# A change to a kernel

A Trainium2 kernel in raw Bass. Each change is traced through the code before it is run; then its result is given, and at the end why.

## The inputs

From the reference program:

~~~python
kernel_name = 'mk_prb_d2_jaxref_r8_d7b606'
~~~

The reference program's inputs, by name, type and shape:

~~~text
L0_attn_x: float32 [16, 512, 128]
L0_attn_wq: float32 [128, 128]
L0_attn_bq: float32 [128]
L0_attn_wk: float32 [32, 128]
L0_attn_bk: float32 [32]
L0_attn_wv: float32 [32, 128]
L0_attn_bv: float32 [32]
L0_attn_wo: float32 [128, 128]
L0_attn_bo: float32 [128]
L0_ffn_norm1_w: float32 [128]
L0_ffn_norm2_w: float32 [128]
L0_ffn_Wq: float32 [128, 128]
L0_ffn_Wdkv: float32 [64, 128]
L0_ffn_Wuk: float32 [128, 64]
L0_ffn_Wuv: float32 [128, 64]
L0_ffn_Wo: float32 [128, 128]
L0_ffn_ln_g: float32 [64]
L0_ffn_ln_b: float32 [64]
L0_ffn_gate_w: float32 [4, 128]
L0_ffn_gate_b: float32 [4]
L0_ffn_W1: float32 [4, 512, 128]
L0_ffn_b1: float32 [4, 512]
L0_ffn_W2: float32 [4, 128, 512]
L0_ffn_b2: float32 [4, 128]
L1_attn_Wq: float32 [128, 128]
L1_attn_bq: float32 [128]
L1_attn_Wk: float32 [128, 8]
L1_attn_bk: float32 [8]
L1_attn_Wv: float32 [128, 8]
L1_attn_bv: float32 [8]
L1_attn_Wo: float32 [128, 128]
L1_attn_bo: float32 [128]
L1_ffn_w_gate: int32 [384, 128]
L1_ffn_w_up: int32 [384, 128]
L1_ffn_w_down: int32 [128, 384]
~~~

## The kernel

This version passes the check below. Parts that the changes do not touch are left out, as marked.

~~~python
from contextlib import ExitStack
import numpy as np
import concourse.bass as bass
from concourse import mybir
F32 = mybir.dt.float32
BF16 = mybir.dt.bfloat16
F32R = mybir.dt.float32r
I32 = mybir.dt.int32
U32 = mybir.dt.uint32
ALU = mybir.AluOpType
ACT = mybir.ActivationFunctionType
AX = mybir.AxisListType
P = 128
BATCH, SEQ, D = 16, 512, 128
TILES = SEQ // P
HEADS, HD = 16, 8
GROUP = 4
GROUPS = HEADS // GROUP
# ... lines 19 to 21 left out
VHEADS = {"M": HEADS, "A": 4, "B": 2}
# ... lines 23 to 27 left out
MOE_ROWS = MOE_TILES * P
# ... lines 29 to 36 left out
_at = 0
for _n, _w in (("before", P), ("ones", P), ("counts", EXPERTS * TILES), ("below", EXPERTS * EXPERTS),
               ("places", MOE_TILES * (EXPERTS - 1))):
    CCOLS[_n] = (_at, _at + _w)
    _at += _w
CN = _at
ROUTE = 12
TILE_EXPERTS, ROWS_OF = 8, 12
FF1 = 384
FCH = FF1 // P
SCALE = float(HD) ** -0.5
PARTS = 3
PRODUCTS = PARTS * PARTS
ROWS1 = PRODUCTS * HD
SHIFT = ROWS1
ROWS2 = SHIFT + 2
TILE = 32
KCH = {"M": D, "A": KV0 * HD, "B": HD}
LOWEST = -3.0e38
MASKED = -1.0e30
WCOLS = {}
_at = 0
for _n, _w in (("a_wq", 128), ("a_wk", KCH["A"]), ("a_wv", 32), ("a_wo", 128),
               ("m_wq", 128), ("m_wqs", 128), ("m_wdkv", LATENT), ("m_wo", 128), ("gate", EXPERTS),
               ("b_wq", 128), ("b_wk", KCH["B"]), ("b_wv", HD), ("b_wo", 128)):
    WCOLS[_n] = (_at, _at + _w)
    _at += _w
WN = _at
VCOLS = {n: i for i, n in enumerate(("a_bq", "a_bk", "norm1", "norm2", "ln_g", "ln_b", "b_bq", "b_bk"))}
VN = len(VCOLS)
RCOLS = {}
_at = 0
for _n, _w in (("a_bv", 32), ("a_bo", 128), ("gate_b", EXPERTS), ("b_bv", HD), ("b_bo", 128)):
    RCOLS[_n] = (_at, _at + _w)
    _at += _w
RN = _at
PERIOD = 12
START = {"M": 3.0, "A": 7.0, "B": 23.0}
BANKS, NPV = 7, 1
LEAD = 1.0
CAUSAL_UNITS = 10
UNITS2 = {"M": CAUSAL_UNITS, "A": 16, "B": 16}
CLUSTERS = {"M": ((0, 4), (4, 8), (8, 10)), "A": ((0, 4), (4, 8), (8, 12), (12, 16)),
            "B": ((0, 4), (4, 8), (8, 12), (12, 16))}
T = dict(x_load=-0.923, x_norm=-0.285, res0=1.007, x_scaled=0.579, turn_xr=0.81, m_q=1.076, split_mq=1.25,
         m_lat=0.943, m_latn=1.53, m_lat_turn=1.55, m_k=1.724, split_mk=1.75, m_v=1.813, turn_xn=2.283, a_q=2.538,
         split_aq=2.701, a_k=2.963, a_v=3.374, split_ak=3.654, pack=0.241, pack_a=1.414, nms=1.16, nmT=1.422,
         lag=1.986, pv_M=3.114, pv=3.265, out_copy=1.188, out_turn=0.125, o_turn=0.162, o_proj=0.382, x2_norm=0.352,
         e0=13.621, x2_scaled=-0.575, turn_r2=-0.382, gate=-0.318, ranks=0.157, route=0.15, route_step=0.027,
         scatter=0.75, xp_in=1.58, xp_turn=2.341, weights=1.141, wgap=0.383, wnext=0.2, up=2.917, step=0.245,
         later=0.194, y_out=0.239, gather=0.618, moe_added=1.279, down=0.03, b0=0.17, x1_scaled=0.177, res1=0.561,
         turn_x1=0.459, b_q=0.641, split_bq=0.281, b_k=0.974, split_bk=0.332, b_v=1.83, ff=1.199, ff_down=0.346)
LATE = {
    "SP": dict(shift_turn=0.351, y_out=0.132, xp_in=0.028, pack=0.082, weights=0.029, x_load=0.013),
    "PE": dict(m_v=-0.035, o_proj=-0.027, m_lat_turn=0.123, b_v=-0.027, ranks=-0.104, a_q=-0.077, turn=-0.047,
               down=0.015, out_turn=0.036),
    "DVE": dict(o_proj=0.024, x1_scaled=0.015, x_scaled=-0.121, x2_norm=0.203, down=-0.031, out_turn=0.131,
               route=-0.039, m_q=0.001, x_norm=0.039, moe_added=0.074, b_v=-0.004),
    "ACT": dict(turn=-0.053, out_copy=-0.081, x_scaled=0.01, shift_turn=0.017, up=-0.013),
# ... lines 96 to 101 stand in the diff
        out.append((t + LEAD, len(out), name, args))
    def split(t, s):
        put(t, "split", s)
        for r in range(PRODUCTS):
            put(t + T["pack_a" if s[0] == "a" else "pack"] + 0.06 * r, "pack", s, r)
    for name in ("x_load", "x_norm", "x_scaled", "m_q", "m_lat", "m_latn", "m_lat_turn", "m_k", "m_v", "a_q", "a_k", "a_v"):
        put(T[name], name)
    put(T["res0"], "res0_start")
    for what in ("xr", "xn"):
        put(T[f"turn_{what}"], "turn", what)
    for s in ("mq", "mk", "aq", "ak"):
        split(T[f"split_{s}"], s)
    for a in "MAB":
# ... lines 115 to 121 stand in the diff
            for u in range(n):
                put(s + T["lag"] + g + (u + 0.5) / n, "score_exp", a, g, u)
            for r, (_, last) in enumerate(CLUSTERS[a]):
                late = T["pv_M" if a == "M" else "pv"] * n / 16
                put(s + T["lag"] + g + (last - 0.5 + late) / n, "probs_v", a, g, r)
            e = s + T["lag"] + g + T["out_copy"]
            if g % 2:
                put(e, "out_copy", a, g // 2)
                put(e + T["out_turn"], "out_turn", a, g // 2)
        e += T["out_turn"] + T["o_turn"]
        put(e, "o_turn", a)
        put(e + T["o_proj"], "o_proj", a)
        if a == "M":
            put(e + T["o_proj"] + T["x2_norm"], "x2_norm")
    e0, step = T["e0"], T["step"]
    put(e0 + T["x2_scaled"], "x2_scaled")
    put(e0 + T["turn_r2"], "turn", "r2")
    put(e0 + T["gate"], "gate")
    put(e0 + T["ranks"], "ranks")
    for k in range(ROUTE):
        put(e0 + T["route"] + T["route_step"] * k, "route", k)
    for t in range(TILES):
        put(e0 + T["scatter"] + 0.07 * t, "scatter", t)
    put(e0 + T["xp_in"], "xp_in")
    for half in range(2):
        put(e0 + T["xp_turn"] + 0.1 * half, "xp_turn", half)
    for j in range(MOE_TILES):
        t = e0 + T["up"] + step * j
        put(t, "up", j)
        put(t + T["later"], "down", j)
        if j < WSLOTS:
            put(e0 + T["weights"] + T["wgap"] * 2 * j, "weights", j)
        if j + WSLOTS < MOE_TILES:
            put(t + T["later"] + T["wnext"], "weights", j + WSLOTS)
    t += T["later"]
    for half in range(2):
        put(t + T["y_out"] - (1 - half) * 3 * step, "y_out", half)
    for half in range(TILES):
        put(t + T["gather"] + 0.07 * half, "gather", half)
    put(t + T["moe_added"], "moe_added")
    t += T["moe_added"]
    b0 = t + T["b0"]
    put(b0, "x1_norm")
    put(b0 + T["x1_scaled"], "x1_scaled")
    put(b0 + T["res1"], "res1_start")
    put(b0 + T["turn_x1"], "turn", "x1")
    for name in ("b_q", "b_k", "b_v"):
        put(b0 + T[name], name)
    for s in ("bq", "bk"):
        split(b0 + T[f"b_{s[1]}"] + T[f"split_{s}"], s)
    for c in range(FCH):
        put(b0 + T["ff"] + 0.02 * c, "ff_up", c)
    put(b0 + T["ff"] + T["ff_down"], "ff_down")
    return out
def ordered(late={}):
    rows = ((t + late.get(name, 0.0), order, name, args) for t, order, name, args in stages())
    return sorted((t % PERIOD, order, name, args, int(t // PERIOD)) for t, order, name, args in rows)
def spare_users(name, *args):
    a, g = (args + (None, None))[:2]
    return {
# ... lines 182 to 186 left out
        "o_proj": [({"M": "x2_ready", "A": "gqa_added", "B": "y_ready"}.get(a), 1)],
# ... lines 188 to 193 left out
    }.get(name, [])
LAST = 2
def kernel_program(nc, x, w_all, w_lat, v_all, r_all, consts, wx, xq, yq, wi_up, wi_down, rope, out):
    table = ordered()
    assert max(row[4] for row in table) == LAST
    kh = {"M": HEADS, "A": KV0, "B": 1}
    nc.disable_value_cache = True
    ctx = ExitStack()
    with ctx:
        def sb(name, shape, dt=F32):
# ... lines 204 to 211 left out
        row = sb("row", [P, RN])
# ... lines 213 to 216 left out
        rot = sb("rot", [P, 2, SEQ])
        ident = sb("ident", [P, P])
        identb = sb("identb", [P, P], BF16)
        mask = sb("mask", [P, SEQ])
# ... lines 221 to 232 left out
        xnT = sb("xnT", [P, SEQ])
        xrT = sb("xrT", [P, SEQ])
        res0 = sb("res0", [P, TILES, D])
        x2 = sb("x2", [P, TILES, D])
        r2T = sb("r2T", [P, SEQ])
        acc = sb("acc", [P, TILES, D])
        x1T = sb("x1T", [P, SEQ])
        x1_parts = sb("x1_parts", [P, 2, SEQ], F32R)
# ... lines 241 to 243 left out
        latT = sb("latT", [P, SEQ])
# ... lines 245 to 247 left out
        rope_s = sb("rope_s", [P, SEQ])
        full = {s: sb(f"full_{s}", [P, SEQ]) for s in "qk"}
        rest = sb("rest", [P, SEQ])
        parts = {s: sb(f"parts_{s}", [P, PARTS, SEQ], BF16) for s in "qk"}
        qp = {a: sb(f"qp_{a}", [P, HEADS, SEQ], BF16) for a in "MBA"}
        kp = {a: sb(f"kp_{a}", [P, kh[a], SEQ], BF16) for a in "MBA"}
        vv = {a: sb(f"vv_{a}", [P, TILES, VHEADS[a], VW]) for a in "MBA"}
        mx = sb("mx", [P, 2, 16])
        minus = sb("minus", [2, SEQ], BF16)
        nms = sb("nms", [P, 2, 2, GROUP, TILES], BF16)
        nmT = sb("nmT", [32, 2, P], BF16)
        NPR = 8
        probs = sb("probs", [P, NPR, SEQ])
        osb = sb("osb", [P, 2, SEQ])
        rc = sb("rc", [P, 2, 32])
        otok = sb("otok", [P, SEQ])
        oT = sb("oT", [P, SEQ])
# ... lines 265 to 286 left out
        hf = sb("hf", [P, FCH, SEQ])
        th = sb("th", [P, SEQ])[:]
        wi = hf[:].rearrange("p c n -> p (c n)").bitcast(I32)
        bank = [pb(f"bank_{i}") for i in range(BANKS)]
        s1 = s2 = misc = bank
        pv = [pb(f"pv_{i}") for i in range(NPV)]
        sig, PER = {}, {}
# ... lines 294 to 302 left out
                ("mq_ps", 2), ("mk_ps", 2), ("rope_dve", 4), ("mq_full", 1), ("mk_full", 1),
                ("lat_ps", 1), ("lat_copied", 1), ("lat_bn", 1), ("lat_stats", 1), ("lat_rstd", 2),
                ("latn_ready", 1), ("latT_ps", 1), ("latT_ready", 1), ("mv_ps", 1), ("mv_ready", 1),
                ("a_ps", 3), ("aq_full", 1), ("ak_full", 1), ("av_ready", 1),
                ("b_ps", 3), ("bq_full", 1), ("bk_full", 1), ("bv_ready", 1),
                ("x2_ready", 1), ("x2_bn", 1), ("x2_stats", 1), ("x2_rstd", 4), ("r2_ready", 1),
                ("gate_ps", 1), ("logits", 1), ("top", 1), ("ties", 1), ("one_hot", 7), ("acc_base", 1),
                ("ranks_ps", 1), ("route", ROUTE), ("r2_out", 16 * TILES), ("xp_loaded", 16), ("xpT_ps", 2), ("xpT_ready", 2),
                ("up_ps", MOE_TILES), ("hid_act", MOE_TILES // 2), ("hid_dve", (MOE_TILES + 1) // 2),
                ("down_ps", MOE_TILES), ("ys", MOE_TILES), ("y_out", 32), ("moe_in", 16 * TILES), ("acc_dve", 1),
                ("gqa_added", 1), ("x1_bn", 1), ("x1_stats", 1), ("x1_rstd", 2), ("x1n_ready", 1), ("res1_ready", 1),
                ("ff_ps", 2 * FCH), ("tanh_done", FCH), ("ff_gate", FCH), ("ff_hid", FCH), ("ffd_ps", 1),
                ("res_b", 1),
                ("y_ready", 1), ("y_stored", 16)):
            declare(name, per)
        for slot in range(WSLOTS):
            declare(f"weights_{slot}", 16 * len(range(slot, MOE_TILES, WSLOTS)))
        for s in ("mq", "mk", "aq", "ak", "bq", "bk"):
            declare(f"{s}_split", 4)
            declare(f"{s}_packed", 16 * PRODUCTS)
        for a in "MBA":
            declare(f"{a}_s1_ps", 64)
            declare(f"{a}_s1_read", 64)
            declare(f"{a}_nms", 2 * GROUPS)
            declare(f"{a}_nmT_ps", GROUPS)
            declare(f"{a}_nmT", GROUPS)
            declare(f"{a}_shift", 16 * GROUPS)
            declare(f"{a}_s2_ps", GROUPS * UNITS2[a])
            declare(f"{a}_exp", GROUPS * UNITS2[a])
            declare(f"{a}_pv", GROUPS * len(CLUSTERS[a]))
            declare(f"{a}_osb", TWOS)
            declare(f"{a}_rc", TWOS)
            declare(f"{a}_otok", TWOS)
            declare(f"{a}_oT", 1)
            declare(f"{a}_o_ps", 1)
        class At:
            def __init__(self, i, o):
                self.i, self.o = i, o
                self.first = i == o
            @property
            def prev(self):
                return At(self.i, self.o + 1)
        def total(b, name, k=None):
            per = PER[name]
            return (b.i - b.o) * per + (per if k is None else k)
        def last_user(b, turn, key, name, k):
            was = turn.get(key)
            turn[key] = (name, k, b.i - b.o)
            if was is None:
                return []
            n, kk, batch = was
            return [(sig[n], batch * PER[n] + kk)]
        def walk(steps, table=table):
            for i in range(BATCH + LAST):
                for _, _, name, args, o in table:
                    if name in steps and 0 <= i - o < BATCH:
                        steps[name](At(i, o), *args)
        SPARE, SLOT, BANK, BANK2 = {}, {}, {}, {}
        for _, _, name, args, _ in table:
# ... lines 362 to 368 stand in the diff
        block = ctx.enter_context(nc.Block())
        def wc(name):
            return w[:, WCOLS[name][0]:WCOLS[name][1]]
        def rowv(name):
            return row[:, RCOLS[name][0]:RCOLS[name][1]]
        def vcol(name, n=P, k=0):
            return vec[0:n, VCOLS[name] + k:VCOLS[name] + k + 1]
        def const(name):
            return cst[:, CCOLS[name][0]:CCOLS[name][1]]
        def expert(j, name):
            return wxs[:, j % WSLOTS, XCOLS[name][0]:XCOLS[name][1]]
        def spread(ap, n):
            return ap.unsqueeze(2).broadcast_to([ap.shape[0], ap.shape[1], n])
        def four(ap):
            return ap.rearrange("p (t d) -> p t d", t=TILES)
        def causal_parts(u):
            kind, h = divmod(u, GROUP)
            if kind == 0:
                return [(h, 0, 0, 512)]
            if kind == 1:
                return [(h, 1, 0, 384), (h, 3, 384, 128)]
            return [(h, 2, 0, 256), (h + 2, 2, 256, 256)]
        def unit_parts(a, u):
            return causal_parts(u) if a == "M" else [(u % GROUP, u // GROUP, 0, SEQ)]
        def last_in_head(a, u, c):
            return c == (2 if a == "M" else TILES - 1)
        KHEAD = {"M": lambda h: h, "A": lambda h: h // (HEADS // KV0), "B": lambda h: 0}
        VHEAD = {"M": lambda h: h, "A": lambda h: h // (HEADS // KV0), "B": lambda h: h // GROUP % 2}
        def q_rows(a, h, rows):
            return qp[a][0:rows, h, :]
        def k_rows(a, h, rows):
            return kp[a][0:rows, KHEAD[a](h), :]
        @block.sync
        def _(sp):
            sp.dma_start(xs[:], x[0].rearrange("(t p) d -> p t d", p=P)).then_inc(sig["x_loaded"], 16)
            for dst, src in ((w, w_all), (wl, w_lat), (vec, v_all), (rot, rope)):
                sp.dma_start(dst[:], src).then_inc(ld_w, 16)
            sp.dma_start(row[:], r_all.partition_broadcast(P)).then_inc(ld_w, 16)
            def load_rest():
                sp.wait_ge(setup_pool, 1)
                for a in "MAB":
                    sp.dma_start(kp[a][SHIFT:ROWS2], minus[:].unsqueeze(1).broadcast_to([2, kh[a], SEQ])) \
                        .then_inc(minus_set, 16)
                sp.dma_start(cst[:], consts).then_inc(ld_const, 16)
                for at in (0, MOE_TILES - TILES):
                    sp.dma_start(rows(xq)[:, at:at + TILES, :], latT[:].rearrange("p (t d) -> p t d", t=TILES)) \
                        .then_inc(ld_zero, 16)
                    sp.wait_ge(ld_zero, 16 * (1 + bool(at)))
                sp.dma_start(wi[:, 0:2 * FF1], wi_up).then_inc(ld_int, 16)
                sp.dma_start(wi[:, 2 * FF1:3 * FF1], wi_down).then_inc(ld_int, 16)
            turn_weights = {}
            def rows(ap):
                return ap.rearrange("(t p) d -> p t d", p=P)
            def xp_in(b):
                sp.wait_ge(sig["r2_out"], total(b, "r2_out"))
                if not b.first:
                    sp.wait_ge(sig["y_out"], total(b.prev, "y_out"))
                sp.dma_start(xp[:], rows(xq)).then_inc(sig["xp_loaded"], 16)
            def weights(b, j):
# ... lines 428 to 430 left out
                for s_last, value in last_user(b, turn_weights, slot, "ys", j + 1):
# ... lines 432 to 449 left out
            def shift_turn(b, a, g):
# ... lines 451 to 454 left out
                sp.dma_start(qp[a][SHIFT:ROWS2, GROUP * g:GROUP * g + GROUP, :], nmT[:, g % 2, :]) \
                    .then_inc(sig[f"{a}_shift"], 16)
            def pack(b, s, r):
# ... lines 458 to 466 left out
                if is_q:
                    dst, src = qp[a][r:ROWS1:PRODUCTS], parts["q"][:, r // PARTS, :]
                else:
                    dst, src = kp[a][r:ROWS1:PRODUCTS], parts["k"][0:KCH[a], r % PARTS, :]
# ... lines 471 to 480 left out
        def _(pe):
# ... lines 482 to 484 left out
            turn_bank, turn_pv = {}, {}
            def misc_bank(b, name, k):
                m = SPARE[name, k]
                for s_last, value in last_user(b, turn_bank, m, name, k):
                    pe.wait_ge(s_last, value)
                return misc[m]
            def in_columns(dst, lhsT, rhs, start=True, stop=True):
                for at in range(0, lhsT.shape[1], TILE):
                    n = min(TILE, lhsT.shape[1] - at)
                    ins = pe.matmul(dst[at:at + n], lhsT[:, at:at + n], rhs, start=start, stop=stop,
                                    tile_position=(0, at))
                return ins
            def turns4(dst, src, name):
                for t in range(TILES):
                    ins = pe.transpose(dst[:, P * t:P * t + P], src[:, t, :], ident[:])
                ins.then_inc(sig[name], 1)
            def turn(b, what):
                src, ready, done = {"xr": (factored, "xr_ready", "xr_T"), "xn": (xn, "xn_ready", "xn_T"),
                                    "r2": (factored, "r2_ready", "r2_T"), "x1": (factored, "x1n_ready", "x1_T")}[what]
                m = misc_bank(b, done, 1)
                pe.wait_ge(sig[ready], total(b, ready))
                turns4(m, src, "turned_" + what)
            def dense(m, n, lhsT, rhs, name):
                in_columns(m[0:n, :], lhsT, rhs).then_inc(sig[name], 1)
            def m_q(b):
                pe.wait_ge(sig["xr_T"], total(b, "xr_T"))
                for j, wn in enumerate(("m_wq", "m_wqs")):
                    dense(misc_bank(b, "rope_dve", 1 + j), P, wc(wn), xrT[:], "mq_ps")
            def m_lat(b):
                pe.wait_ge(sig["xr_T"], total(b, "xr_T"))
                m = misc_bank(b, "lat_copied", 1)
                for t in range(TILES):
                    ins = in_columns(m[:, LATENT * t:LATENT * t + LATENT], xrT[:, P * t:P * t + P], wc("m_wdkv"))
                ins.then_inc(sig["lat_ps"], 1)
            def m_lat_turn(b):
                m = misc_bank(b, "latT_ready", 1)
                pe.wait_ge(sig["latn_ready"], total(b, "latn_ready"))
                for t in range(TILES):
                    ins = pe.transpose(m[0:LATENT, P * t:P * t + P], latn[:, t, :], ident[:])
                ins.then_inc(sig["latT_ps"], 1)
            def m_k(b):
                pe.wait_ge(sig["latT_ready"], total(b, "latT_ready"))
                for j in range(2):
                    dense(misc_bank(b, "rope_dve", 3 + j), P, wl[:, P * j:P * j + P], latT[:], "mk_ps")
            def values(b, src, weight, width, done, name):
                m = misc_bank(b, done, 1)
                for t in range(TILES):
                    ins = in_columns(m[:, width * t:width * t + width], src[:, P * t:P * t + P], weight)
                ins.then_inc(sig[name], 1)
            def m_v(b):
                values(b, latT, wl[:, 2 * P:3 * P], P, "mv_ready", "mv_ps")
            def a_q(b):
                pe.wait_ge(sig["xn_T"], total(b, "xn_T"))
                dense(misc_bank(b, "aq_full", 1), P, wc("a_wq"), xnT[:], "a_ps")
            def a_k(b):
                dense(misc_bank(b, "ak_full", 1), KCH["A"], wc("a_wk"), xnT[:], "a_ps")
            def a_v(b):
                values(b, xnT, wc("a_wv"), KV0 * HD, "av_ready", "a_ps")
            def b_q(b):
                pe.wait_ge(sig["x1_T"], total(b, "x1_T"))
                dense(misc_bank(b, "bq_full", 1), P, wc("b_wq"), x1T[:], "b_ps")
            def b_k(b):
                dense(misc_bank(b, "bk_full", 1), KCH["B"], wc("b_wk"), x1T[:], "b_ps")
            def b_v(b):
                values(b, x1T, wc("b_wv"), HD, "bv_ready", "b_ps")
            def score_max(b, a, g, u):
                n = 16 * g + u
                if n == 0:
                    low = a.lower()
                    pe.wait_ge(sig[f"{low}q_packed"], total(b, f"{low}q_packed"))
# ... lines 555 to 563 stand in the diff
                pe.wait_ge(sig[f"{a}_nms"], total(b, f"{a}_nms", 2 * g + 2))
                pe.transpose(m[:].bitcast(BF16)[0:32, 0:P], nms[:, g % 2].rearrange("p s j t -> p (s j t)"), identb[:]) \
                    .then_inc(sig[f"{a}_nmT_ps"], 1)
            def score_exp(b, a, g, u):
                n = UNITS2[a] * g + u
                if u == 0:
                    pe.wait_ge(sig[f"{a}_shift"], total(b, f"{a}_shift", 16 * (g + 1)))
                for s_last, value in last_user(b, turn_bank, BANK2[a, g, u], f"{a}_exp", n + 1):
                    pe.wait_ge(s_last, value)
                for part, (hh, c, col, q) in enumerate(unit_parts(a, u)):
                    h = GROUP * g + hh
                    scores = s2[BANK2[a, g, u]][:, col:col + q]
                    ins = in_columns(scores, k_rows(a, h, ROWS2)[:, P * c:P * c + P], q_rows(a, h, ROWS2)[:, SEQ - q:SEQ],
                                     part == 0, a != "M")
                if a == "M":
                    cols = [col for _, _, col, _ in unit_parts(a, u)]
                    if len(cols) == 1:
                        ins = in_columns(s2[BANK2[a, g, u]][:, 0:P], identb[:], late_keys[:], False, True)
                    else:
                        blocks = s2[BANK2[a, g, u]][:].rearrange("p (b n) -> p b n", n=P)[:, 0:cols[1] // P + 1:cols[1] // P]
                        ins = in_columns(blocks, identb[:], late_keys[:].unsqueeze(1).broadcast_to([P, 2, P]), False, True)
                ins.then_inc(sig[f"{a}_s2_ps"], 1)
            def probs_v(b, a, g, r):
                first, end = CLUSTERS[a][r]
                probabilities = f"{a}_exp"
                pe.wait_ge(sig[probabilities], total(b, probabilities, UNITS2[a] * g + end))
                if g == 0 and r == 0:
                    values_in = f"{a.lower()}v_ready"
                    pe.wait_ge(sig[values_in], total(b, values_in))
                if r == 0 and g % 2 == 0:
                    for s_last, value in last_user(b, turn_pv, 0, f"{a}_osb", g // 2 + 1):
                        pe.wait_ge(s_last, value)
                parts = [(u, *part) for u in range(first, end) for part in unit_parts(a, u)]
                for u, hh, c, col, q in sorted(parts, key=lambda part: (part[2], part[1])):
                    ins = pe.matmul(pv[0][32 * hh:32 * hh + VW, SEQ - q:SEQ],
                                    vv[a][:, c, VHEAD[a](GROUP * g + hh), :], probs[:, SLOT[a, g, u], col:col + q],
                                    start=(c == 0 and g % 2 == 0), stop=(last_in_head(a, u, c) and g % 2 == 1),
                                    tile_position=(0, 32 * hh))
                ins.then_inc(sig[f"{a}_pv"], 1)
            def o_proj(b, a):
                m = misc_bank(b, {"M": "x2_ready", "A": "gqa_added", "B": "y_ready"}[a], 1)
                pe.wait_ge(sig[f"{a}_oT"], total(b, f"{a}_oT"))
                for t in range(TILES):
                    ins = in_columns(m[:, P * t:P * t + P], oT[:, P * t:P * t + P], wc(f"{a.lower()}_wo"))
                ins.then_inc(sig[f"{a}_o_ps"], 1)
            def gate(b):
                m = misc_bank(b, "logits", 1)
                pe.wait_ge(sig["r2_T"], total(b, "r2_T"))
                for t in range(TILES):
                    ins = in_columns(m[:, EXPERTS * t:EXPERTS * t + EXPERTS], r2T[:, P * t:P * t + P], wc("gate"))
                ins.then_inc(sig["gate_ps"], 1)
            def ranks(b):
                if b.first:
                    pe.wait_ge(ld_const, 16)
                m = misc_bank(b, "route", 1)
                pe.wait_ge(sig["one_hot"], total(b, "one_hot"))
                chosen = oneh[:].rearrange("p t e -> p (t e)")
                n = TILES * EXPERTS
                in_columns(m[:, 0:n], const("before"), chosen, True, False)
                for t in range(1, TILES):
                    in_columns(m[:, EXPERTS * t:n], const("ones"), chosen[:, 0:n - EXPERTS * t], False, t == TILES - 1)
                for t in range(TILES):
                    ins = in_columns(m[:, n:n + EXPERTS], const("ones"), chosen[:, EXPERTS * t:EXPERTS * t + EXPERTS],
# ... lines 627 to 634 left out
            def up(b, j):
# ... lines 636 to 639 left out
                for c in range(HCH):
                    ins = in_columns(m[:, P * c:P * c + P], expert(j, "w1")[:, P * c:P * c + P],
                                     xpT[:, P * j:P * j + P])
                ins.then_inc(sig["up_ps"], 1)
            def down(b, j):
# ... lines 645 to 647 left out
                for c in range(HCH):
                    ins = in_columns(m[:, 0:D], hid[:, j % HSLOTS, c, :], expert(j, "w2")[:, D * c:D * c + D],
# ... lines 650 to 661 left out
            def ff_down(b):
                m = misc_bank(b, "res_b", 1)
                pe.wait_ge(sig["ff_hid"], total(b, "ff_hid"))
                for t in range(TILES):
                    for c in range(FCH):
                        ins = in_columns(m[:, P * t:P * t + P], hf[:, c, P * t:P * t + P], wd[:, c, :],
                                         c == 0, c == FCH - 1)
                ins.then_inc(sig["ffd_ps"], 1)
            steps = dict(turn=turn, m_q=m_q, m_lat=m_lat, m_lat_turn=m_lat_turn, m_k=m_k, m_v=m_v,
                         a_q=a_q, a_k=a_k, a_v=a_v, b_q=b_q, b_k=b_k, b_v=b_v, score_max=score_max,
# ... lines 672 to 674 left out
        def _(v):
# ... lines 676 to 700 left out
            def x_scaled(b):
# ... lines 702 to 709 left out
                last_user(b, turn_factored, 0, "turned_xr", 1)
            def x2_scaled(b):
                last_user(b, turn_factored, 0, "r2_out", 16 * TILES)
            def x1_scaled(b):
                v.wait_ge(sig["x1_rstd"], total(b, "x1_rstd"))
                for s_last, value in last_user(b, turn_factored, 0, "turned_x1", 1):
                    v.wait_ge(s_last, value)
                normed(factored, acc, l1mv, sq1[:, 1], "x1n_ready")
            def rope_mul(b, s, first, factor):
                for s_last, value in last_user(b, turn_full, s[1], f"{s}_split", 4):
                    v.wait_ge(s_last, value)
                for j, dst in enumerate((full[s[1]], rope_s)):
                    v.wait_ge(sig[f"{s}_ps"], total(b, f"{s}_ps", j + 1))
                    if j:
                        for s_last, value in last_user(b, turn_full, "rope_s", f"{s}_full", 1):
                            v.wait_ge(s_last, value)
                    v.scalar_tensor_tensor(out=dst[:], in0=misc[SPARE["rope_dve", first + j]][:],
                                                  scalar=factor, in1=rot[:, j, :], op0=ALU.mult, op1=ALU.mult) \
                                                      .then_inc(sig["rope_dve"], 1)
            def m_q(b):
                rope_mul(b, "mq", 1, SCALE)
            def m_k(b):
                rope_mul(b, "mk", 3, 1.0)
            def m_lat(b):
                v.wait_ge(sig["lat_ps"], total(b, "lat_ps"))
                if not b.first:
                    v.wait_ge(sig["latn_ready"], total(b.prev, "latn_ready"))
                v.tensor_copy(lat[:].rearrange("p t n -> p (t n)"),
                                     misc[SPARE["lat_copied", 1]][:, 0:TILES * LATENT]).then_inc(sig["lat_copied"], 1)
                v.wait_ge(sig["lat_copied"], total(b, "lat_copied"))
                if not b.first:
                    v.wait_ge(sig["lat_rstd"], total(b.prev, "lat_rstd"))
                stats(b, lat, lbn, lmv, "lat_bn", "lat_stats")
            def m_latn(b):
                v.wait_ge(sig["lat_rstd"], total(b, "lat_rstd"))
                if not b.first:
                    v.wait_ge(sig["latT_ps"], total(b.prev, "latT_ps"))
                normed(latn, lat, lmv, lsq[:, 1], "latn_ready")
            def m_lat_turn(b):
                v.wait_ge(sig["latT_ps"], total(b, "latT_ps"))
                if not b.first:
                    v.wait_ge(sig["mv_ps"], total(b.prev, "mv_ps"))
                if b.first:
                    v.wait_ge(ld_zero, 16 * 2)
                v.tensor_scalar(latT[0:LATENT, :], misc[SPARE["latT_ready", 1]][0:LATENT, :],
                                       vcol("ln_g", LATENT), vcol("ln_b", LATENT), ALU.mult, ALU.add) \
                                           .then_inc(sig["latT_ready"], 1)
            def written_by_act(b, s):
                last_user(b, turn_full, s[1], f"{s}_split", 4)
            def value(b, a, ps, bias, done):
                n = kh[a]
                v.wait_ge(sig[ps], total(b, ps, 3))
                if b.first:
                    v.wait_ge(setup_pool, 2)
                else:
                    v.wait_ge(sig[f"{a}_pv"], total(b.prev, f"{a}_pv"))
                src = misc[SPARE[done, 1]][:, 0:TILES * n * HD].rearrange("p (t h d) -> p t h d", t=TILES, d=HD)
                halves = [(vv[a][:, :, odd:VHEADS[a]:2, VHALF * odd:VHALF * odd + HD], slice(odd if n > 1 else 0, n, 2))
                          for odd in range(2)]
                bv = rowv(bias).rearrange("p (h d) -> p h d", d=HD).unsqueeze(1).broadcast_to([P, TILES, n, HD])
                for dst, heads in halves:
                    ins = v.tensor_tensor(dst, src[:, :, heads], bv[:, :, heads], ALU.add)
                ins.then_inc(sig[done], 1)
            def score_max(b, a, g, u):
                n = 16 * g + u
                t, j = u // GROUP, u % GROUP
                at = TILES * j + t
                if u == 0:
                    for s_last, value in last_user(b, turn_mx, g % 2, f"{a}_nms", 2 * g + 2):
                        v.wait_ge(s_last, value)
                if a != "M":
                    v.wait_ge(sig[f"{a}_s1_ps"], total(b, f"{a}_s1_ps", n + 1))
# ... lines 782 to 790 stand in the diff
                for s_last, value in last_user(b, turn_osb, g % 2, f"{a}_otok", g + 1):
                    v.wait_ge(s_last, value)
                v.transpose(osb[:, g % 2, :], pv[0][:]).then_inc(sig[f"{a}_osb"], 1)
            def out_turn(b, a, g):
                v.wait_ge(sig[f"{a}_osb"], total(b, f"{a}_osb", g + 1))
                m = osb[:, g % 2, :].rearrange("p (k h c) -> p k h c", h=2, c=VHALF)
                r = rc[:, g % 2, :].rearrange("p (k h) -> p k h", h=2)
                v.reciprocal(r, m[:, :, :, HD]).then_inc(sig[f"{a}_rc"], 1)
                v.wait_ge(sig[f"{a}_rc"], total(b, f"{a}_rc", g + 1))
                if g == 0:
                    for s_last, value in last_user(b, turn_otok, 0, f"{a}_oT", 1):
                        v.wait_ge(s_last, value)
                dst = otok[:].rearrange("p (k g h d) -> p k g h d", g=TWOS, h=2, d=HD)[:, :, g]
                v.tensor_tensor(dst, m[:, :, :, 0:HD], r.unsqueeze(3).broadcast_to([P, SEQ // TILE, 2, HD]), ALU.mult) \
                    .then_inc(sig[f"{a}_otok"], 1)
            def o_turn(b, a):
                v.wait_ge(sig[f"{a}_otok"], total(b, f"{a}_otok"))
                for s_last, value in last_user(b, turn_oT, 0, f"{a}_o_ps", 1):
                    v.wait_ge(s_last, value)
                v.transpose(oT[:], otok[:]).then_inc(sig[f"{a}_oT"], 1)
            def o_proj(b, a):
                v.wait_ge(sig[f"{a}_o_ps"], total(b, f"{a}_o_ps"))
                if a == "M":
                    if not b.first:
                        v.wait_ge(sig["r2_ready"], total(b.prev, "r2_ready"))
                    if not b.first:
                        v.wait_ge(sig["acc_base"], total(b.prev, "acc_base", 1))
                    m = misc[SPARE["x2_ready", 1]][:]
                    v.tensor_tensor(x2[:], four(m), xn[:], ALU.add).then_inc(sig["x2_ready"], 1)
                if a == "A":
                    v.wait_ge(sig["acc_base"], total(b, "acc_base", 1))
                    m = misc[SPARE["gqa_added", 1]][:]
                    v.tensor_tensor(acc[:], four(m), acc[:], ALU.add).then_inc(sig["gqa_added"], 1)
                if a == "B":
                    v.wait_ge(sig["res_b"], total(b, "res_b"))
                    m = misc[SPARE["y_ready", 1]][:]
                    v.tensor_tensor(res1[:], four(m), res1[:], ALU.add).then_inc(sig["y_ready"], 1)
            def x2_norm(b):
                v.wait_ge(sig["x2_ready"], total(b, "x2_ready"))
                if not b.first:
                    v.wait_ge(sig["x2_rstd"], total(b.prev, "x2_rstd"))
                stats(b, x2, bn[:, 1], mv[:, 1], "x2_bn", "x2_stats")
            def gate(b):
                if b.first:
                    v.wait_ge(ld_int, 16 * 2)
                    v.tensor_scalar(wgu[:], wi[:, 0:2 * FF1], 1.0, None, ALU.mult).then_inc(setup_dve, 1)
                    v.tensor_scalar(wd[:].rearrange("p c d -> p (c d)"), wi[:, 2 * FF1:3 * FF1], 1.0 / 127.0, 0.5 / 127.0 ** 2,
                                    ALU.mult, ALU.mult).then_inc(setup_dve, 1)
                v.wait_ge(sig["gate_ps"], total(b, "gate_ps"))
                if not b.first:
                    v.wait_ge(sig["one_hot"], total(b.prev, "one_hot"))
                m = misc[SPARE["logits", 1]][:, 0:TILES * EXPERTS].rearrange("p (t e) -> p t e", t=TILES)
                v.tensor_tensor(lg[:], m, rowv("gate_b").unsqueeze(1).broadcast_to([P, TILES, EXPERTS]),
                                       ALU.add).then_inc(sig["logits"], 1)
                v.wait_ge(sig["logits"], total(b, "logits"))
                v.tensor_reduce(lmax[:], lg[:], AX.X, ALU.max).then_inc(sig["top"], 1)
                v.wait_ge(sig["top"], total(b, "top"))
                v.tensor_tensor(eq[:], lg[:], spread(lmax[:], EXPERTS), ALU.is_equal).then_inc(sig["ties"], 1)
            def route(b, k):
                if k == 0:
# ... lines 851 to 854 left out
                if k == 0:
                    ins = v.tensor_copy(rk[:], misc[SPARE["route", 1]][:, 0:(TILES + 1) * EXPERTS])
# ... lines 857 to 889 left out
            def up(b, j):
                last = last_user(b, turn_hid, j % HSLOTS, "down_ps", j + 1)
# ... lines 892 to 896 left out
                m = misc[SPARE["hid_dve", j // 2 + 1]]
# ... lines 898 to 901 left out
            def down(b, j):
                v.wait_ge(sig["down_ps"], total(b, "down_ps", j + 1))
                v.tensor_tensor(xp[:, j, :], misc[SPARE["ys", j + 1]][:, 0:D], expert(j, "b2"), ALU.add) \
# ... lines 905 to 914 left out
            def ff_up(b, c):
                v.wait_ge(sig["tanh_done"], total(b, "tanh_done", c + 1))
                v.scalar_tensor_tensor(out=th, in0=th, scalar=1.0, in1=misc[SPARE["ff_gate", c + 1]][:],
# ... lines 918 to 922 left out
                v.tensor_tensor(hf[:, c, :], th, misc[SPARE["ff_hid", c + 1]][:], ALU.mult) \
                    .then_inc(sig["ff_hid"], 1)
            def ff_down(b):
                v.wait_ge(sig["ffd_ps"], total(b, "ffd_ps"))
                v.wait_ge(sig["res1_ready"], total(b, "res1_ready"))
                v.tensor_tensor(res1[:], four(misc[SPARE["res_b", 1]][:]), res1[:], ALU.add).then_inc(sig["res_b"], 1)
            steps = dict(x_norm=x_norm, x_scaled=x_scaled, x1_scaled=x1_scaled, x2_scaled=x2_scaled,
# ... lines 930 to 935 left out
                         score_max=score_max, out_copy=out_copy, out_turn=out_turn, o_turn=o_turn, o_proj=o_proj,
# ... lines 937 to 940 left out
        def _(act):
# ... lines 942 to 951 left out
            def turn(b, what):
# ... lines 953 to 958 left out
                src = misc[SPARE[what + "_T", 1]][:]
# ... lines 960 to 971 left out
            def x_scaled(b):
                act.wait_ge(sig["xn_ready"], total(b, "xn_ready"))
                for s_last, value in last_user(b, turn_factored, 0, "turned_xr", 1):
                    act.wait_ge(s_last, value)
                scaled(xn, sq[:, 6], "xr_ready")
            def x2_scaled(b):
                act.wait_ge(sig["x2_rstd"], total(b, "x2_rstd"))
                for s_last, value in last_user(b, turn_factored, 0, "r2_out", 16 * TILES):
                    act.wait_ge(s_last, value)
                scaled(x2, sq2[:, 3], "r2_ready")
            def x1_scaled(b):
                last_user(b, turn_factored, 0, "turned_x1", 1)
            def m_v(b):
# ... lines 985 to 989 left out
                two = 2 * GROUP
                src = misc[SPARE["mv_ready", 1]][:].rearrange("p (n j d) -> p n j d", j=two, d=HD)
                dst = vv["M"][:].rearrange("p t h c -> p (t h) c").rearrange("p (n j) c -> p n j c", j=two)
                for odd in range(2):
                    heads = slice(GROUP * odd, GROUP * odd + GROUP)
                    ins = act.activation(dst[:, :, heads, VHALF * odd:VHALF * odd + HD], src[:, :, heads, :], ACT.Copy)
                ins.then_inc(sig["mv_ready"], 1)
            def shift_turn(b, a, g):
                for s_last, value in last_user(b, turn_nmT, g % 2, f"{a}_shift", 16 * (g + 1)):
                    act.wait_ge(s_last, value)
                act.wait_ge(sig[f"{a}_nmT_ps"], total(b, f"{a}_nmT_ps", g + 1))
                act.activation(nmT[:, g % 2, :], misc[SPARE[f"{a}_nmT", g + 1]][:].bitcast(BF16)[0:32, 0:P],
                               ACT.Copy).then_inc(sig[f"{a}_nmT"], 1)
            def score_exp(b, a, g, u):
# ... lines 1004 to 1007 left out
                for s_last, value in last_user(b, turn_probs, slot, f"{a}_pv", len(CLUSTERS[a]) * g + r + 1):
                    act.wait_ge(s_last, value)
                act.activation(probs[:, slot, :], s2[BANK2[a, g, u]][:], ACT.Exp).then_inc(sig[f"{a}_exp"], 1)
            def xp_turn(b, half):
# ... lines 1012 to 1014 left out
                first, end = ((0, SEQ), (SEQ, MOE_ROWS))[half]
                act.activation(xpT[:, first:end], misc[SPARE["xpT_ready", half + 1]][:, 0:end - first], ACT.Identity,
                               scale=vcol("norm2")).then_inc(sig["xpT_ready"], 1)
            def up(b, j):
                last = last_user(b, turn_hid, j % HSLOTS, "down_ps", j + 1)
# ... lines 1020 to 1024 left out
                m = misc[SPARE["hid_act", j // 2 + 1]]
# ... lines 1026 to 1029 left out
            def ff_up(b, c):
# ... lines 1031 to 1033 left out
                act.activation(th, misc[SPARE["ff_gate", c + 1]][:], ACT.Tanh, scale=0.5 / 127.0) \
                    .then_inc(sig["tanh_done"], 1)
            def written_by_dve(b, s):
                last_user(b, turn_full, s[1], f"{s}_split", 4)
            def query(b, s, ps, bias):
                act.wait_ge(sig[ps], total(b, ps, 1))
                for s_last, value in last_user(b, turn_full, s[1], f"{s}_split", 4):
                    act.wait_ge(s_last, value)
                act.activation(full[s[1]][:], misc[SPARE[f"{s}_full", 1]][:], ACT.Identity, bias=scaled_bias[:, bias:bias + 1],
                               scale=SCALE).then_inc(sig[f"{s}_full"], 1)
            def key(b, s, ps, bias, n):
                act.wait_ge(sig[ps], total(b, ps, 2))
                for s_last, value in last_user(b, turn_full, s[1], f"{s}_split", 4):
                    act.wait_ge(s_last, value)
                act.activation(full[s[1]][0:n, :], misc[SPARE[f"{s}_full", 1]][0:n, :], ACT.Identity,
# ... lines 1049 to 1057 left out
        def _(pool):
# ... lines 1059 to 1068 left out
            link(pool.memset(mask[:], 0.0))
            link(pool.affine_select(out=mask[:, SEQ - P:SEQ], in_=mask[:, SEQ - P:SEQ], compare_op=ALU.is_ge,
# ... lines 1071 to 1078 left out
            def values_setup():
                for a in "MBA":
                    link(pool.memset(vv[a][:], 0.0))
                    for h in range(VHEADS[a]):
                        one = VHALF * (h // (GROUP if a == "M" else 1) % 2) + HD
# ... lines 1084 to 1120 left out
            def split(b, s):
# ... lines 1122 to 1124 left out
                for s_last, value in last_user(b, turn_parts, s[1], f"{s}_packed", 16 * PRODUCTS):
# ... lines 1126 to 1130 left out
            def shift_split(b, a, g):
                pool.wait_ge(sig[f"{a}_s1_read"], total(b, f"{a}_s1_read", 16 * (g + 1)))
                for s_last, value in last_user(b, turn_nms, g % 2, f"{a}_nmT_ps", g + 1):
                    pool.wait_ge(s_last, value)
                top = mx[:, g % 2, :].rearrange("p (j t) -> p j t", j=GROUP)
# ... lines 1136 to 1205 left out
def kernel(**inputs):
# ... lines 1207 to 1212 left out
    head, pair, odd, ch_of = np.unravel_index(np.arange(D), (GROUP, TWOS, 2, HD))
    o_at = HD * (GROUP * (2 * pair + odd) + head) + ch_of
# ... lines 1215 to 1238 left out
    at, row = np.arange(P), np.arange(EXPERTS)
# ... lines 1240 to 1249 left out
    angle = np.arange(SEQ, dtype=np.float32)[:, None] * inv_freq[None, :]
# ... lines 1251 to 1255 left out
    arrays, args = {}, []
    for name, arr in (("x", attn("x")), ("w_all", w_all), ("w_lat", w_lat), ("v_all", v_all), ("r_all", r_all),
# ... lines 1258 to 1260 left out
        args.append(nc.dram_tensor(name, arr.shape, mybir.dt.from_np(arr.dtype), kind="ExternalInput").ap())
    args.append(nc.dram_tensor("out", (BATCH, SEQ, D), F32, kind="ExternalOutput").ap())
    args[7:7] = [nc.dram_tensor(name, (MOE_ROWS, D), F32).ap() for name in ("xq", "yq")]
    kernel_program(nc, *args)
    r = run_bass_kernel_spmd(nc, [arrays], core_ids=[0])
    return r.results[0]["out"]
~~~

## The check

Each version is built for the chip and then run in the instruction-level simulator with its race detector on. The run must end, and the outputs must be finite and agree with the reference within bounds. A version can fail by a data race, a semaphore race, a deadlock, NaN or inf, wrong values, a read of memory that it has not written, or a refusal by the build. The simulator fills memory that was never written with NaN and refuses most reads of bytes that still belong to an earlier tile.

## Change 1, to the kernel above

~~~diff
--- before.py
+++ after.py
@@ -96,6 +96,9 @@
     "POOL": dict(x_norm=0.051, x1_norm=0.184, x2_norm=0.042, m_lat=0.1, gate=-0.056, m_q=0.069, m_k=-0.063,
                res1_start=-0.147, scatter=-0.042, res0_start=0.015, shift_split=-0.039),
 }
+def bank_units(a, u):
+    n = {0: GROUP, 1: 2}.get(u // GROUP, 1) if a == "M" else 1
+    return range(u - u % n, u - u % n + n)
 def stages():
     out = []
     def put(t, name, *args):
@@ -115,7 +118,7 @@
         s = START[a]
         for g in range(GROUPS):
             for u in range(16):
-                put(s + g + u / 16, "score_max", a, g, u)
+                put(s + g + bank_units(a, u)[0] / 16, "score_max", a, g, u)
             put(s + g + T["nms"], "shift_split", a, g)
             put(s + g + T["nmT"], "shift_turn", a, g)
             n = UNITS2[a]
@@ -362,7 +365,9 @@
             for key in spare_users(name, *args):
                 SPARE[key] = (len(SPARE) + len(BANK) + len(BANK2)) % BANKS
             if name == "score_max":
-                BANK[args] = (len(SPARE) + len(BANK) + len(BANK2)) % BANKS
+                a, g, u = args
+                if u == bank_units(a, u)[0]:
+                    BANK[args] = (len(SPARE) + len(BANK) + len(BANK2)) % BANKS
             if name == "score_exp":
                 SLOT[args] = len(SLOT) % NPR
                 BANK2[args] = (len(SPARE) + len(BANK) + len(BANK2)) % BANKS
@@ -555,9 +560,12 @@
                     pe.wait_ge(sig[f"{low}k_packed"], total(b, f"{low}k_packed"))
                 t, h = u // GROUP, GROUP * g + u % GROUP
                 keys = P * (t + 1) if a == "M" else SEQ
-                for s_last, value in last_user(b, turn_bank, BANK[a, g, u], f"{a}_s1_read", n + 1):
-                    pe.wait_ge(s_last, value)
-                in_columns(s1[BANK[a, g, u]][:, 0:keys], q_rows(a, h, ROWS1)[:, P * t:P * t + P],
+                units = bank_units(a, u)
+                if u == units[0]:
+                    for s_last, value in last_user(b, turn_bank, BANK[a, g, u], f"{a}_s1_read", 16 * g + units[-1] + 1):
+                        pe.wait_ge(s_last, value)
+                col = keys * (u - units[0])
+                in_columns(s1[BANK[a, g, units[0]]][:, col:col + keys], q_rows(a, h, ROWS1)[:, P * t:P * t + P],
                            k_rows(a, h, ROWS1)[:, 0:keys]).then_inc(sig[f"{a}_s1_ps"], 1)
             def shift_turn(b, a, g):
                 m = misc_bank(b, f"{a}_nmT", g + 1)
@@ -782,9 +790,11 @@
                     v.tensor_reduce(mx[:, g % 2, at:at + 1], s1[BANK[a, g, u]][:], AX.X, ALU.max) \
                         .then_inc(sig[f"{a}_s1_read"], 1)
                 else:
-                    v.wait_ge(sig["M_s1_ps"], total(b, "M_s1_ps", n + 1))
-                    keys, bank = P * (t + 1), s1[BANK[a, g, u]]
-                    v.tensor_tensor_reduce(bank[:, 0:keys], bank[:, 0:keys], mask[:, SEQ - keys:SEQ], 1.0, LOWEST,
+                    keys, units = P * (t + 1), bank_units(a, u)
+                    v.wait_ge(sig["M_s1_ps"], total(b, "M_s1_ps", 16 * g + units[-1] + 1))
+                    col = keys * (u - units[0])
+                    scores = s1[BANK[a, g, units[0]]][:, col:col + keys]
+                    v.tensor_tensor_reduce(scores, scores, mask[:, SEQ - keys:SEQ], 1.0, LOWEST,
                                            ALU.add, ALU.max, mx[:, g % 2, at:at + 1]).then_inc(sig["M_s1_read"], 1)
             def out_copy(b, a, g):
                 v.wait_ge(sig[f"{a}_pv"], total(b, f"{a}_pv", len(CLUSTERS[a]) * (2 * g + 2)))
~~~

### Trace

1. The hunks in order.
 - New `bank_units(a, u)`: a range of units that share one PSUM bank.
 - `stages()`: the `score_max` time uses the group's first unit.
 - Bank table: `BANK` gets a key only for the first unit of a group, so the modulo-7 rotation shifts for all later keys.
 - PE `score_max`: the bank wait is taken once per group, for a later `s1_read` count. The output moves to columns `col:col+keys`.
 - DVE `score_max` for M: it waits for the group's last `M_s1_ps` count, then reduces in place over the column slice.

2. `bank_units` by hand, GROUP = 4.
 - M, u = 0..3: u // 4 = 0, n = 4, range 0..3.
 - M, u = 4, 5: n = 2, range 4..5. u = 6, 7: 6 % 2 = 0, range 6..7.
 - M, u = 8..15: n = 1.
 - A and B: the conditional covers the whole `.get(...)`, so n = 1.
 - With `t = u // GROUP`, all units of a group share t and therefore `keys`.

3. Does every slice fit one bank?
 - t = 0: keys 128, col 0, 128, 256, 384, end 512.
 - t = 1: keys 256, col 0 and 256, end 512.
 - t = 2: col 0, end 384. t = 3: col 0, end 512.
 - At fp32, 512 columns are 2 KiB, exactly one bank. PE and DVE compute the same `col`, slices within a group are disjoint, and nothing runs over the edge.

4. Is every `BANK` key that is read also created?
 - PE uses `BANK[a, g, u]` only under `u == units[0]`, and `BANK[a, g, units[0]]` otherwise.
 - DVE for M uses `units[0]`. Its A/B branch keeps `BANK[a, g, u]`, where u is its own first unit.
 - The loop `a, g, u = args` binds names in `kernel_program`, but the step functions take their own parameters, so no closure is disturbed. No lookup misses.

5. Accumulation bits. Unit 1's `in_columns` has start=True on the same bank and the same four quadrants as unit 0. Does that destroy unit 0's scores?
 - The Trainium skill's PSUM page says `first_mm` clears the written bits of the bank × quadrant, not the data.
 - Each score block is a single matmul per quadrant with start and stop both true, so no later matmul accumulates onto unit 0's columns. Its values stay readable.
 - The four 32-column tiles all use row position 0, so no two row tiles meet in one bank.

6. Bank conflict: can DVE touch the bank while PE still writes another slice?
 - DVE waits `total(b, "M_s1_ps", 16 * g + units[-1] + 1)`. For g = 0: units 0..3 all wait for 4; 4 and 5 for 6; 6 and 7 for 8; unit 8 for 9. For g = 3 the last waits for 64. Batch b adds 64 per batch.
 - PE increments `M_s1_ps` once per unit, on the last matmul of `in_columns`, and the skill's tensor page states that matmuls complete in program order. The count 4 therefore means that all four slices are written. DVE never starts inside a group that PE still fills.

7. The other direction: can the next user of the bank overwrite slices not yet reduced?
 - `last_user` records `16 * g + units[-1] + 1` of `M_s1_read`: 4, 6, 8, 9, …, 16 for g = 0. DVE increments that semaphore once per unit, in the order 0, 1, 2, 3.
 - The next PE user of that bank, whether a score, a `score_exp` or a `misc_bank`, waits for the group's last reduction. For 4 this covers the in-place writes of units 0 to 3 as well.
 - Units 1 to 3 take no wait themselves, but they follow unit 0 on PE, and unit 0's wait already freed the bank. Could another user slip in between? See step 8.

8. Issue order. The group's units get identical times: g = 0, 4.0 after LEAD for units 0..3, 4.25 for 4 and 5, 4.375 for 6 and 7.
 - Rows sort by `(t % PERIOD, order, ...)`, and order is `len(out)`, consecutive within the loop. `late` adds the same amount to each because they share the name.
 - No row can therefore sort between units 0 and 3, on PE or DVE. M scores run from 4.0 to just under 8.0, away from the wrap at 12, so a group does not split across it. The bank stays with the group.

9. Deadlock: DVE now blocks at unit 0 until PE has done unit 3. Does PE need DVE in between?
 - Between units 0 and 3 PE issues only those matmuls, and the only conditional waits stand at n == 0 (packed) and at u == units[0] (bank). Nothing in the middle needs DVE progress.
 - `mx` reuse is guarded at u == 0 as before. `shift_split` waits `16 * (g + 1)` reads at time +1.16, after unit 15 at +15/16, and that time is unchanged.

10. Rotation. M now takes 1 + 2 + 4 + 4 = 11 banks per g instead of 16, 20 fewer over four g.
 - Inside the table seven banks are still handed out cyclically, at a subset of the former times, so equal bank numbers lie no closer in time than before there.
 - At the wrap, the distance between uses of one bank depends on the table's total modulo 7, which changes and can become small. Is a short distance a fault? `last_user` works from PE's real order, so a short distance costs a wait.
 - It would deadlock only if the reader stood behind this PE work. At the wrap the users printed include A's and B's scores and A's `score_exp`. DVE follows the scores in the same relative order, and the ACT reader of an exp needs only a probs slot.
 - For a 16-unit phase, exp 12 reuses the slot of exp 4, whose cluster ends at (7.5 + 3.265)/16, before 12.5/16. That release is earlier on PE.
 - Some spare tables and LATE rows are left out, so this closes for the printed rows only.

11. Values and DVE operands. `mask[:, SEQ - keys:SEQ]` still puts the triangular last 128 columns over the slice's last 128 keys.
 - `at = TILES * j + t` gives each unit its own `mx` column. The in-place operands remain fp32 PSUM with mask in SBUF, so one tensor input comes from PSUM. Slices begin at multiples of 512 bytes. The operation and its bounds are unchanged.
 - `M_s1_ps` still has one incrementer, PE, and repeated waits on the same value are harmless.

12. Weighing. No fault was found. The riskiest new access is DVE's in-place reduction of unit 0's 128 columns in a bank where PE fills three more slices. It is closed by the wait for `16 * g + units[-1] + 1`, and the reuse is closed by the same count on `M_s1_read`. What remains is the shifted rotation across unseen rows, where a cycle is possible but not indicated. The forecast is a pass.

Verdict before the run: it passes the check (chance of passing: 89 in 100).

### Result

The version passed the check. It also gave the right result on a Trainium2 chip.

## Why change 1 passed

A near version failed with a data race:

~~~text
PsumBankConflict: PSUM bank conflict (core 0): DVE READ(bank_0) and the earlier PE WRITE(bank_0) both use PSUM bank 0, partitions 0-31, and nothing orders them: the earlier instruction is PE instruction #78 and engine DVE is only synchronized with PE instructions through #69.
Prior Instruction I-3678 :  PE Matmult out=[dt.float32@bank_0_set+384:[[512, 32], [1, 128]]] in=[dt.bfloat16@kp_M_set+1536:[[8192, 72], [1, 128]], dt.bfloat16@qp_M_set+1536:[[8192, 72], [1, 32]]] start_tensor_calc=True stop_tensor_calc=True tile_size=(128, 32) tile_position=(0, 0) 
[cut]
~~~

From that version to this one:

~~~diff
--- before.py
+++ after.py
@@ -791,6 +791,6 @@
                         .then_inc(sig[f"{a}_s1_read"], 1)
                 else:
-                    v.wait_ge(sig["M_s1_ps"], total(b, "M_s1_ps", n + 1))
                     keys, units = P * (t + 1), bank_units(a, u)
+                    v.wait_ge(sig["M_s1_ps"], total(b, "M_s1_ps", 16 * g + units[-1] + 1))
                     col = keys * (u - units[0])
                     scores = s1[BANK[a, g, units[0]]][:, col:col + keys]
~~~

The riskiest point is DVE reducing unit 0 while PE still writes the rest of the group into the same bank. For M, units 0 to 3 now fill columns 0, 128, 256 and 384 of one bank, and `in_columns` issues four 32-column matmuls per unit. DVE now waits for `16 * g + units[-1] + 1`, which at g = 0 is 4 for all four units.

The near version waited for `n + 1`, so unit 0 started at count 1. Its message names a DVE read of bank_0 and a PE write at `bank_0_set+384`, 128 columns wide, with `kp_M_set+1536` as input: head 3, unit 3 of the first group. Four matmuls per unit make #78 the first of unit 3 and #69 the last of unit 0, exactly where count 1 leaves DVE; that DVE is reading unit 0 is likely, since its columns are not printed.

The deciding rule is the Trainium skill's PSUM page, and the message agrees: two engines may not use one bank and quadrant together, even at disjoint columns. Before the change each unit had its own bank, so `n + 1` sufficed. In the other direction, PE's next user waits for the group's last `M_s1_read`.

The trace in hindsight. The forecast was right. Step 6 decided it: it ran the wait as 4, 6, 8 and 9 for the first group and tied count 4 to PE finishing all four slices. Step 7 closed bank reuse with the matching read counts. One detail of step 10 is false: it says that `LATE` rows are left out, but all five are printed, the `POOL` row in the diff; of the two, only entries of `spare_users` are left out. It does not change the forecast.

Step 10 rested partly on those left-out entries; the passing run settles that the shifted rotation does not deadlock in this program. The chip's right result is separate evidence for the same version.

To carry over. When several matmul outputs are packed into one PSUM bank, check that the first reader waits for the last write into that bank, and the next writer for the last read, because disjoint columns do not separate two engines.
